# A change to a kernel

A Trainium2 kernel in raw Bass. Each change is traced through the code before it is run; then its result is given, and at the end why.

## The inputs

The reference program's inputs, by name, type and shape:

~~~text
x: float32 [6250, 128]
src: int32 [200000]
dst: int32 [200000]
edge_type_200: int32 [200000]
L0_gnn_emb_rel: float32 [200, 128]
L0_gnn_loop_weight: float32 [128, 128]
L0_gnn_attn_fc_w: float32 [128, 384]
L0_gnn_attn_fc2_w: float32 [1, 128]
L1_gnn_rel_embed: float32 [200, 128]
L1_gnn_W_r1: float32 [128, 128]
L1_gnn_W_sl1: float32 [128, 128]
L1_gnn_W_el1: float32 [128, 128]
L1_gnn_W_r2: float32 [128, 128]
L1_gnn_W_sl2: float32 [128, 128]
L1_gnn_W_el2: float32 [128, 128]
~~~

## The kernel

This version passes the check below. Parts that the changes do not touch are left out, as marked.

~~~python
from contextlib import ExitStack, contextmanager
import concourse.bass as bass
from concourse import mybir
F32 = mybir.dt.float32
BF16 = mybir.dt.bfloat16
I32 = mybir.dt.int32
I16 = mybir.dt.int16
ALU = mybir.AluOpType
ACT = mybir.ActivationFunctionType
AX = mybir.AxisListType.X
P = 128
N, D, R, E = 6250, 128, 200, 200000
R2 = R - P
TN = 125
NT = N // TN
PAIRS = NT // 2
C = 33
HC = C // 2
WIN = C * P
GRAN = 32
EP = 125
EW = E // EP
NS = EW // GRAN
HW = 132
CUTS = ((0, 112), (112, EP))
G = 5
KG = N // G
TG = TN // G
GC = 2
GW = GC * P // GRAN
GB = 128
NGB = -(-KG // GB)
KGP = NGB * GB
HI = NT
CW = G * HI
JB = 5
BT = TG // JB
BCH = JB * GC
HGR = 32
NHG = KGP // HGR
HNODES = HGR * G
XP = 25
NXP = NT // XP
QB = 4
QK = 4
QW = WIN // (QB * QK)
RING = 12
BIG = 1e30
SHIFT = 128.0
NBK = 2
RD = 4
HS = HI + 2
HH = HS // 2
ND3 = 3 * D
SLOPE = (1.0 / 8.0 + 1.0 / 3.0) / 2.0
EPS = 1e-5
NBMAX = -(-E // WIN)
PADW = -(-(NBMAX * WIN) // P) - E // P + 1
PAD = P * PADW
NODST = 16383.0
GRP = 4
NG = -(-C // GRP)
TGRP = 8
NTG = -(-C // TGRP)
L0_LINKS = 37
PIECES = []
for t_ in range(NT - 1):
    for h_ in range(t_ + 1, HI, HH):
        PIECES.append((0, t_, h_, min(h_ + HH, HI)))
LOWER = len(PIECES)
for t_ in range(NT):
    PIECES += [(1, t_, 0, HH), (1, t_, HH, HS)]
PIECES_TO = []
for m_, (k_, t_, h_, e_) in enumerate(PIECES):
    if e_ == (HI if k_ == 0 else HS):
        PIECES_TO.append(m_ + 1)
assert EP * EW == E and NS * GRAN == EW and NT * TN == N and KG * G == N and TG * G == TN and BT * JB == TG
assert QB * QK * QW == WIN and QW % C == 0 and CW <= 256 and NXP * XP == NT and NBMAX * WIN <= E + PAD
SEQ = {}
for k_ in range(QK):
    SEQ["dr", 0, k_] = len(SEQ)
for t_ in range(NT):
    if t_ + 1 < NT:
        for k_ in range(QK):
            SEQ["dr", t_ + 1, k_] = len(SEQ)
    if t_ == 0:
        for b_ in range(NGB):
            SEQ["idx", b_] = len(SEQ)
    for k_ in range(3 * BT):
        SEQ["cnt", t_, k_] = len(SEQ)
class Chain:
    def __init__(self, eng, sem, passed):
        self.passed = passed
        self.eng, self.sem, self.base, self.count = eng, sem, 0, 0
    def link(self, ins):
        ins.then_inc(self.sem, 1)
        self.count += 1
        self.eng.wait_ge(self.sem, self.base + self.count)
    def link_alone(self, ins):
        self.link(ins)
        self.eng.nop().then_inc(self.passed, 1)
    @contextmanager
    def turns(self, turn, each, turns):
        outer = self.base + self.count
        self.base, self.count = outer + turn * each, 0
        yield
        assert self.count == each, (self.count, each)
        self.base, self.count = outer + turns * each, 0
def build(nc, x, src, dst, etype, emb_rel, loop_w, fc_w, fc2_w, rel_emb, W_r, W_sl, W_el, out):
    ctx = ExitStack()
    with ctx:
        def sb(name, shape, dt=F32):
            return ctx.enter_context(nc.sbuf_tensor(name, shape, dt))
        def sem(name):
            return ctx.enter_context(nc.semaphore(name))
        def dram(name, shape, dt):
            return nc.dram_tensor(name, shape, dt, kind="Internal").ap()
        d16, e16 = dram("dst16", (E,), I16), dram("etype16", (E,), I16)
        rec = dram("edge_records", (E // GRAN + 6, 2 * GRAN), F32)
        starts = dram("group_starts", (KGP + 8,), F32)
        drs = dram("edge_terms", (2, 3, WIN), F32)
        counts = dram("counts", (NT, P, HS * TN), BF16)
        x1d = dram("dense_input", (N, D), F32)
        rows0 = dram("rows0", (N, HW), F32)
        srcp, dstp, etp = (dram(n, (E + PAD,), I32) for n in ("src_padded", "dst_padded", "etype_padded"))
        table = [dram("rows_general", (N, HW), F32), dram("rows1", (N, D), F32), dram("rows2", (N, D), F32)]
        AW = 46464
        arena = sb("arena", [P, AW])
        at_ = [0]
        def here(word):
            at_[0] = word
        def carve(shape, dt=F32):
            n = 1
            for d_ in shape[1:]:
                n *= d_
            size = n
            n = n if dt in (F32, I32) else -(-n // 2)
            v_ = arena[:, at_[0]:at_[0] + n]
            at_[0] += n
            assert at_[0] <= AW, at_[0]
            if dt != F32:
# ... lines 142 to 148 left out
        ROWS_AT = at_[0]
        rows = carve([P, 2, C, HW])
        hot = carve([P, RING, P])
        HOTB_AT = at_[0]
        hotb = carve([P, C, P], BF16)
        toh = carve([P, C, R], BF16)
        LIST_AT = at_[0]
# ... lines 156 to 159 left out
        AT_AT = at_[0]
        AT = carve([P, HI, TN], BF16)
        OHM_AT = at_[0]
# ... lines 163 to 182 left out
        IDX_AT = 16000 - 2 * KGP
        SRC_AT = at_[0]
        srcl = carve([P, EW], I32)
        REC_AT = at_[0]
# ... lines 187 to 231 left out
        niso = sb("niso", [P, NT])
        srcw = sb("srcw", [P, 2, C], I32)
        dstw = sb("dstw", [P, 2, C], I32)
        etw = sb("etw", [P, 2, C], I32)
# ... lines 236 to 243 left out
        FS = sb("FS", [P, C])
        LS = sb("LS", [P, C])
# ... lines 246 to 251 left out
        M = sb("M", [P, C])
# ... lines 253 to 257 left out
        XY = sb("XY", [1, 2, P])
# ... lines 259 to 294 left out
        bank = [ctx.enter_context(nc.psum_tensor(f"bank{i}", [P, 512], F32)) for i in range(8)]
# ... lines 296 to 299 left out
        S = {}
# ... lines 301 to 304 left out
        def s(name):
            if name not in S:
                S[name] = s(spare.pop()) if name.startswith("g_") else sem(name)
            return S[name]
        def seq(*key):
            return SEQ[key]
        def every(t, k):
            return t[k * XP:(k + 1) * XP]
# ... lines 313 to 347 left out
        ROWS_STORED = 16 * 2 * NXP
        def sp_fast(sp):
            def load_lists(t):
                first = sp.value_load(plan_i[0:1, t:t + 1], min_val=0, max_val=E - WIN)
                if t >= 2:
                    sp.wait_ge(s("u_done"), t - 1)
                for a, w in ((src, srcw), (dst, dstw), (etype, etw)):
                    sp.dma_start(w[:, t % 2, :], a[bass.ds(first, WIN)].rearrange("(p c) -> p c", c=C)).then_inc(s("ld_w%d" % (t % 2)), 16)
                sp.dma_start(xt[0:TN, t % 3, :], x[t * TN:(t + 1) * TN]).then_inc(s("ld_xt%d" % (t % 3)), 16)
                return first
            def load_wide(t, first):
                if t >= 1:
                    sp.wait_ge(s("pb"), seq("dr", t - 1, QK - 1) + 1)
                for a, w in ((d16, dB), (e16, eB)):
                    sp.dma_start(w[:], a[bass.ds(first, WIN)].partition_broadcast(P)).then_inc(s("ld_wide"), 16)
            def reshape_terms(t):
                sp.wait_ge(s("ev"), seq("dr", t, QK - 1) + 1)
                for b in range(QB):
                    sp.dma_start(drs[t % 2, :, b * QK * QW:(b + 1) * QK * QW], drow[GRAN * b:GRAN * b + 3].rearrange("p k w -> p (k w)"))\
                        .then_inc(s("dr_stored"), 16)
                sp.wait_ge(s("dr_stored"), 16 * QB * (t + 1))
                if t >= 1:
                    sp.wait_ge(s("dr_summed"), t)
                sp.dma_start(drw[:], drs[t % 2].rearrange("j (p c) -> p j c", c=C)).then_inc(s("ld_dr"), 16)
            def store_counts(t):
                sp.wait_ge(s("ev"), seq("cnt", t, 3 * BT - 1) + 1)
                sp.dma_start(counts[t][:, 0:HI * TN], AT[:, :, :].rearrange("p h d -> p (h d)")).then_inc(s("at_stored"), 16)
                sp.wait_ge(s("cte"), 2 * t + 2)
                sp.dma_start(counts[t][:, HI * TN:HS * TN], ctb[:, t % 2, :, :].rearrange("p h d -> p (h d)")).then_inc(s("at_stored"), 16)
            def store_x1(t):
                sp.wait_ge(s("x1_ready"), t + 1)
                sp.dma_start(x1d[t * TN:(t + 1) * TN], yr[0:TN, t % 2, :]).then_inc(s("x1_stored"), 16)
            def load_piece(m):
                k, t, h0, h1 = PIECES[m]
                sp.wait_ge(s("at_stored"), 32 * (t + 1))
                if m >= RD:
                    sp.wait_ge(s("piece_done"), m - RD + 1)
                sp.dma_start(ring[:, m % RD, 0:h1 - h0, :].rearrange("p h d -> p (h d)"), counts[t][:, h0 * TN:h1 * TN])\
                    .then_inc(s("ring%d" % (m % RD)), 16)
            sp.wait_ge(s("pad_ready"), 1)
            sp.dma_start(rec[E // GRAN:E // GRAN + 6], agg2[0:6, 0, 0:2 * GRAN]).then_inc(s("st_rec"), 16)
            f0 = load_lists(0)
            sp.wait_ge(s("st_l16"), 64)
            load_wide(0, f0)
            f1 = load_lists(1)
            load_wide(1, f1)
            reshape_terms(0)
            sp.wait_ge(s("recs_ready"), 1)
            for a, b in CUTS:
                sp.dma_start(rec[0:E // GRAN].rearrange("(p j) r -> p j r", p=EP)[a:b], recs[a:b]).then_inc(s("st_rec"), 16)
            for t in range(NT):
                if t + 2 < NT:
                    f2 = load_lists(t + 2)
                    load_wide(t + 2, f2)
                if t + 1 < NT:
                    reshape_terms(t + 1)
                else:
                    for m in range(RD):
                        load_piece(m)
                if t < NT - 1:
                    store_x1(t)
                store_counts(t)
            store_x1(NT - 1)
            def load_x1(t):
                if t >= 3:
                    sp.wait_ge(s("x1_used"), t - 2)
                sp.dma_start(xt[0:TN, t % 3, :], x1d[t * TN:(t + 1) * TN]).then_inc(s("ld_x1%d" % (t % 3)), 16)
            def store_out(t):
                sp.wait_ge(s("o_ready"), t + 1)
                sp.dma_start(out[t * TN:(t + 1) * TN], yo[0:TN, t % 4, :]).then_inc(s("out%d" % (t % 4)), 16)
            for m in range(RD, LOWER):
                load_piece(m)
            sp.wait_ge(s("x1_stored"), 16 * NT)
            for t in range(3):
                load_x1(t)
            for t in range(NT):
                for m in (LOWER + 2 * t, LOWER + 2 * t + 1):
                    if m >= RD:
                        load_piece(m)
                if t >= 2:
                    store_out(t - 2)
                    if t + 1 < NT:
                        load_x1(t + 1)
            for t in (NT - 2, NT - 1):
                store_out(t)
            for j in range(4):
                sp.wait_ge(s("out%d" % j), 16 * len(range(j, NT, 4)))
        def pool_shared(pool):
            pool.iota(iota_i[:], [[1, 256]], base=0, channel_multiplier=0).then_inc(s("iotas"), 1)
            pool.iota(thr_i[:], [[TN, NT + 1]], base=0, channel_multiplier=0).then_inc(s("iotas"), 1)
            pool.iota(kcol_i[:], [[CW * GB, NGB]], base=0, channel_multiplier=CW).then_inc(s("iotas"), 1)
            pool.iota(pcol_i[:], [[0, 1]], base=0, channel_multiplier=1).then_inc(s("iotas"), 1)
            pool.memset(ident[:], 0.0).then_inc(s("pool_c"), 1)
            pool.memset(tri[:], 0.0).then_inc(s("pool_c"), 1)
            pool.wait_ge(s("pool_c"), 1)
            pool.affine_select(out=ident[:], in_=ident[:], compare_op=ALU.not_equal, fill=1.0, base=0,
                               pattern=[[-1, P]], channel_multiplier=1).then_inc(s("consts"), 1)
            pool.wait_ge(s("pool_c"), 2)
            pool.affine_select(out=tri[:], in_=tri[:], compare_op=ALU.is_ge, fill=1.0, base=0,
                               pattern=[[-1, P]], channel_multiplier=1).then_inc(s("tri_ready"), 1)
            pool.wait_ge(s("ld_dst"), 48)
            pool.tensor_scalar(d16s[0:EP], dall[0:EP], SHIFT, None, ALU.add).then_inc(s("d16_ready"), 1)
            pool.wait_ge(s("ld_et"), 32)
            pool.tensor_scalar(e16s[0:EP], etl[0:EP], SHIFT, None, ALU.add).then_inc(s("e16_ready"), 1)
        def pool_fast(pool):
            pool.wait_ge(s("st_rows"), ROWS_STORED)
            for t in range(NT):
                q = t % 2
                pool.wait_ge(s("ld_w%d" % q), 48 * (t // 2 + 1))
                if t == 1:
                    pool.wait_ge(s("st_rec"), 48)
                    pool.wait_ge(s("gi_ready"), 1)
                    for b in range(NGB):
                        pool.indirect_dma_start(
                            out=recw[:, b, :, :].rearrange("p a b -> p (a b)"), out_offset=None,
                            in_=rec.rearrange("(a j) r -> a j r", j=GW),
                            in_offset=bass.IndirectOffsetOnAxis(ap=gidx[:, b:b + 1], axis=1)).then_inc(s("ld_rec%d" % b), 16)
                if t >= 2:
                    pool.wait_ge(s("acc_c"), C * (t - 1))
                for c in range(C):
                    pool.indirect_dma_start(
                        out=rows[:, q, c, :], out_offset=None, in_=rows0,
                        in_offset=bass.IndirectOffsetOnAxis(ap=srcw[:, q, c:c + 1], axis=0)).then_inc(s("gath%d" % q), 16)
        def act_shared(act):
            for d_, s_ in ((w2[:], fc2_w.rearrange("a k -> k a")), (wfc[:], fc_w),
                           (embr[0:P, 0, :], emb_rel[0:P]), (embr[0:R2, 1, :], emb_rel[P:R]), (wlp[:, 0:D], loop_w)):
                act.dma_start(d_, s_).then_inc(s("ld_att"), 16)
            for d_, s_ in ((relr[0:P, 0, :], rel_emb[0:P]), (relr[0:R2, 1, :], rel_emb[P:R]),
                           (wall[:, 0, 0:D], W_el[0]), (wall[:, 0, D:2 * D], W_sl[0]), (wall[:, 0, 2 * D:ND3], W_r[0]),
                           (wall[:, 1, 0:D], W_el[1]), (wall[:, 1, D:2 * D], W_sl[1]), (wall[:, 1, 2 * D:ND3], W_r[1])):
                act.dma_start(d_, s_).then_inc(s("ld_wgt"), 16)
            for k in range(NXP):
                act.wait_ge(s("ld_x%d" % k), 32)
                act.activation(xs[0:EP, k * XP:(k + 1) * XP, 0:D], xin[0:EP, k * XP:(k + 1) * XP, :], ACT.Copy).then_inc(s("xs_copied"), 1)
        def act_evac(act, n, o, i):
            act.wait_ge(s("pb"), n + 1)
            act.activation(o, i, ACT.Copy).then_inc(s("ev"), 1)
        def act_fast(act):
            def terms(t):
                if t >= 1:
                    act.wait_ge(s("dr_stored"), 16 * QB * t)
                for k in range(QK):
                    n = seq("dr", t, k)
                    act_evac(act, n, drow[0:99, k, :], bank[4 + n % NBK][0:99, 0:QW])
            def types_in(t):
                act.wait_ge(s("ct_ps"), t + 1)
                act.activation(ctd[0:TN, :], bank[3][0:TN, 0:R], ACT.Copy).then_inc(s("ctd_ready"), 1)
            def types(t):
                act.wait_ge(s("ct_done"), t + 1)
                if t >= 2:
                    act.wait_ge(s("at_stored"), 32 * (t - 1))
                    act.wait_ge(s("pd0"), t - 1)
                act.activation(ctb[:, t % 2, 0, :], bank[3][:, 2 * P:2 * P + TN], ACT.Copy).then_inc(s("cte"), 1)
                act.activation(ctb[0:R2, t % 2, 1, :], bank[3][0:R2, 3 * P:3 * P + TN], ACT.Copy).then_inc(s("cte"), 1)
            def batch(t, j):
                if j == 0 and t >= 1:
                    act.wait_ge(s("at_stored"), 32 * t)
                    act.wait_ge(s("pd0"), t)
                for i in range(3):
                    n = seq("cnt", t, 3 * j + i)
                    w = 2 if i < 2 else 1
                    d0 = (j * JB + 2 * i) * G
                    act_evac(act, n, AT[:, :, d0:d0 + w * G], bank[4 + n % NBK][:, 0:w * CW].rearrange("p (d h) -> p h d", h=HI))
            def self_in(t):
                act.wait_ge(s("xT"), t + 1)
                act.activation(nT[:, 0, 0:TN], bank[1][:, 0:TN], ACT.Copy).then_inc(s("xTc"), 1)
            def roots(t):
                act.wait_ge(s("var"), t + 1)
                act.activation(nv[0:TN, 1, :], nv[0:TN, 0, :], ACT.Sqrt).then_inc(s("rs1"), 1)
            def node_t(n):
                act.wait_ge(s("hT"), n + 1)
                if n < NT:
                    act.activation(nT[:, 1, 0:TN], bank[6][:, ND3:ND3 + TN], ACT.Copy).then_inc(s("hTc"), 1)
                else:
                    act.activation(nT[:, n % 2, 0:TN], bank[n % 2][:, 0:TN], ACT.Copy).then_inc(s("hTc"), 1)
            def node_a(k, t):
                n = k * NT + t
                b_ = bank[6] if k == 0 else bank[2 + n % 2]
                act.wait_ge(s("nm"), n + 1)
                act.activation(hs[k][0:TN, t, 0:D], b_[0:TN, 2 * D:ND3], ACT.Copy).then_inc(s("h0"), 1)
                if n >= 2:
                    act.wait_ge(s("res_set"), n - 1)
                act.activation(slt[0:TN, n % 2, :], b_[0:TN, D:2 * D], ACT.Copy, scale=niso[0:TN, t:t + 1]).then_inc(s("h0"), 1)
            def node_b(k, t):
                n = k * NT + t
                act.wait_ge(s("r1"), n + 1)
                act.activation(hs[k][0:TN, t, D:2 * D], tmp[0:TN, n % 2, :], ACT.Copy).then_inc(s("h1"), 1)
            act.wait_ge(s("relT_ps"), 1)
            act.activation(relT[:], bank[2][:, 0:R], ACT.Copy).then_inc(s("relT_c"), 1)
            self_in(0)
            terms(0)
            types_in(0)
            types(0)
            for t in range(NT):
                if t + 1 < NT:
                    self_in(t + 1)
                if t >= 1:
                    node_b(0, t - 1)
                if t == NT - 1:
                    for j in range(BT):
                        batch(t, j)
                act.wait_ge(s("z_ready"), t + 1)
                act.activation(wexp[:, 0:C], z[:, 0:C], ACT.Exp).then_inc(s("w_ready"), 1)
                act.wait_ge(s("w_ready"), t + 1)
                for c in range(C):
                    n = t * C + c
                    if n >= RING:
                        act.wait_ge(s("acc_c"), n - RING + 1)
                    act.activation(hot[:, n % RING, :], hotb[:, c, :], ACT.Copy, scale=wexp[:, c:c + 1]).then_inc(s("wm"), 1)
                if t + 1 < NT:
                    terms(t + 1)
                if t == 0:
                    roots(0)
# ... lines 561 to 569 left out
                elif t < NT - 1:
# ... lines 571 to 579 left out
                    node_a(0, t)
                else:
                    roots(t)
                    node_t(t)
# ... lines 584 to 607 left out
        def pe_fast(pe):
            pe.wait_ge(s("consts"), 2)
            pe.wait_ge(s("ld_wgt"), 16 * 8)
            def self_in(t):
                pe.wait_ge(s("ld_xt%d" % (t % 3)), 16 * (t // 3 + 1))
                if t >= 1:
                    pe.wait_ge(s("self_used"), t)
                pe.transpose(bank[1][:, 0:TN], xt[0:TN, t % 3, :], ident[0:TN, 0:TN]).then_inc(s("xT"), 1)
            def self_out(t):
                pe.wait_ge(s("xTc"), t + 1)
                pe.matmul(bank[1][0:TN, P:P + D + 1], nT[:, 0, 0:TN], wlp[:, 0:D + 1], start=True, stop=True).then_inc(s("self_ps"), 1)
            def before(n):
                if n >= NBK:
                    pe.wait_ge(s("ev"), n - NBK + 1)
                return bank[4 + n % NBK]
            def terms(t):
                pe.wait_ge(s("hotT_ready"), t + 1)
                for k in range(QK):
                    n = seq("dr", t, k)
                    b_ = before(n)
                    for b in range(QB):
                        o = b_[GRAN * b:GRAN * b + 3, 0:QW]
                        cs = slice((b * QK + k) * QW, (b * QK + k + 1) * QW)
                        pe.matmul(o, Zd[0:TN, t % 2, 0:3], hotT[0:TN, cs], start=True, stop=False)
                        pe.matmul(o, Zr[:, 0, 0:3], tohT0[:, cs], start=False, stop=False)
                        r = pe.matmul(o, Zr[0:R2, 1, 0:3], tohT1[0:R2, cs], start=False, stop=True)
                    r.then_inc(s("pb"), 1)
            def types_in(t):
                pe.wait_ge(s("hot_ready"), t + 1)
                if t >= 1:
                    pe.wait_ge(s("cte"), 2 * t)
                for c in range(C):
                    r = pe.matmul(bank[3][0:TN, 0:R], hotb[:, c, 0:TN], toh[:, c, :], start=(c == 0), stop=(c == C - 1))
                r.then_inc(s("ct_ps"), 1)
            def types(t):
                pe.wait_ge(s("ctd_ready"), t + 1)
                pe.matmul(bank[3][:, 2 * P:2 * P + TN], ctd[0:TN, 0:P], identb[0:TN, 0:TN], start=True, stop=True)
                pe.matmul(bank[3][0:R2, 3 * P:3 * P + TN], ctd[0:TN, P:R], identb[0:TN, 0:TN], start=True, stop=True).then_inc(s("ct_done"), 1)
            def degree(t):
                pe.wait_ge(s("cte"), 2 * t + 2)
                o = bank[2][0:TN, D + 2:D + 3]
                pe.matmul(o, ctb[:, t % 2, 0, :], onesb[:, 0:1], start=True, stop=False)
                pe.matmul(o, ctb[0:R2, t % 2, 1, :], onesb[0:R2, 0:1], start=False, stop=True)
            def batch(t, j):
                pe.wait_ge(s("oh"), BT * t + j + 1)
                sl = (BT * t + j) % 2
                for i in range(3):
                    n = seq("cnt", t, 3 * j + i)
                    b_ = before(n)
                    for gi in range(2 * i, min(2 * i + 2, JB)):
                        for c in range(GC):
                            r = pe.matmul(b_[:, (gi - 2 * i) * CW:(gi - 2 * i + 1) * CW], ohl[:, sl, gi * GC + c, :], ohm[:, sl, gi * GC + c, :],
                                          start=(c == 0), stop=(c == GC - 1))
                    r.then_inc(s("pb"), 1)
            def x1_in(t):
                pe.wait_ge(s("x1_ready"), t + 1)
                if t >= 1:
                    pe.wait_ge(s("row_read"), t)
                pe.transpose(bank[6][:, ND3:ND3 + TN], yr[0:TN, t % 2, :], ident[0:TN, 0:TN]).then_inc(s("hT"), 1)
            def x1_node(t):
                pe.wait_ge(s("hTc"), t + 1)
                pe.matmul(bank[6][0:TN, 0:ND3], nT[:, 1, 0:TN], wall[:, 0, :], start=True, stop=True).then_inc(s("nm"), 1)
            def row(t):
                pe.wait_ge(s("ev"), seq("cnt", t, 3 * BT - 1) + 1)
                pe.wait_ge(s("h0"), 2 * t + 2)
                pe.wait_ge(s("hs_ready"), t + 1)
                o = bank[6][0:TN, 0:ND3]
                for h in range(t + 1):
                    pe.matmul(o, AT[0:TN, h, :], hs0[0:TN, h, :], start=(h == 0), stop=False)
                pe.matmul(o, ctb[:, t % 2, 0, :], relW[:, 0, 0, :], start=False, stop=False)
                pe.matmul(o, ctb[0:R2, t % 2, 1, :], relW[0:R2, 0, 1, :], start=False, stop=True).then_inc(s("pd0"), 1)
# ... lines 679 to 690 left out
            for t in range(NT):
                q = t % 2
                if t + 1 < NT:
                    self_in(t + 1)
                else:
                    row(t - 1)
                    for j in range(BT):
# ... lines 698 to 744 left out
            def node_t(t):
                n = NT + t
                pe.wait_ge(s("h_ready"), t + 1)
                pe.transpose(bank[n % 2][:, 0:TN], h1r[0:TN, t % 4, :], ident[0:TN, 0:TN]).then_inc(s("hT"), 1)
            def node_m(t):
                n = NT + t
                pe.wait_ge(s("hTc"), n + 1)
                if t >= 2:
                    pe.wait_ge(s("r1"), n - 1)
                    pe.wait_ge(s("h0"), 2 * (n - 1))
                pe.matmul(bank[2 + n % 2][0:TN, 0:ND3], nT[:, n % 2, 0:TN], wall[:, 1, :], start=True, stop=True).then_inc(s("nm"), 1)
            AMID = {2: (node_t, NT - 3), 3: (node_m, NT - 4), 6: (node_t, NT - 2), 7: (node_m, NT - 3),
                    10: (node_t, NT - 1), 11: (node_m, NT - 2), 15: (node_m, NT - 1)}
            for m, (k, t, h0, h1) in enumerate(PIECES):
                job = t if k == 0 else NT - 1 + t
                first = t + 1 if k == 0 else 0
                last = HI if k == 0 else HS
                o = bank[4 + job % 2][0:TN, 0:ND3]
                if h0 == first and job >= 2:
                    pe.wait_ge(s("sum_read"), job - 1)
                pe.wait_ge(s("ring%d" % (m % RD)), 16 * (m // RD + 1))
                for h in range(h0, h1):
                    if k == 0 and t == 0:
                        if h == 26:
                            x1_in(NT - 1)
                        if h == 34:
                            x1_node(NT - 1)
                        if h == NT - 1:
                            pe.wait_ge(s("hs_ready"), NT)
                    if k == 1 and t == 0:
                        if h in AMID:
                            step, tile = AMID[h]
# ... lines 777 to 779 left out
                    if h < HI:
                        r = pe.matmul(o, ring[0:TN, m % RD, h - h0, :], hs[k][0:TN, h, :], start=(h == first), stop=(h == last - 1))
                    else:
                        n_ = P if h == HI else R2
                        r = pe.matmul(o, ring[0:n_, m % RD, h - h0, :], relW[0:n_, k, h - HI, :], start=False, stop=(h == last - 1))
                r.then_inc(s("piece_done"), 1)
                if h1 == last:
                    if k == 0 and t == 1:
                        row(NT - 1)
                    if k == 0 and t >= 2:
                        node_t(t - 2)
                    if k == 0 and t >= 3:
                        node_m(t - 3)
        def dve_shared(v, link):
# ... lines 794 to 846 left out
            def scores(k):
                v.wait_ge(s("ld_x%d" % k), 32)
                if k >= 1:
                    v.wait_ge(s("s_ready"), k)
                ts = slice(k * XP, (k + 1) * XP)
                link(v.tensor_tensor(prod[0:EP], xin[0:EP, ts, :], vb[0:EP, None, 0:D].broadcast_to([EP, XP, D]), ALU.mult))
                v.tensor_reduce(xs[0:EP, ts, D], prod[0:EP], AX, ALU.add).then_inc(s("s_ready"), 1)
# ... lines 854 to 859 left out
            v.wait_ge(s("ld_tst"), 16)
            v.wait_ge(s("ld_gst"), 32)
            v.wait_ge(s("s_ready"), NXP)
            tcnt, tws = tst[0:1, 0, 0:NT + 1], tst[0:1, 1, 0:NT]
            v.tensor_scalar(gst[:, 2, :], gst[:, 0, :], -1.0, 0.0, ALU.add, ALU.max)
            link(v.tensor_scalar(tws, tcnt[:, 0:NT], -1.0, 0.0, ALU.add, ALU.max))
            v.tensor_scalar(gst[:, 2, :], gst[:, 2, :], float(E // GRAN - GW), None, ALU.min)
            link(v.tensor_scalar(tws, tws, float((E - WIN) // GRAN), None, ALU.min))
            v.tensor_copy(gidx[:], gst[:, 2, :]).then_inc(s("gi_ready"), 1)
            v.tensor_scalar(plan_i[0:1, 0:NT], tws, float(GRAN), None, ALU.mult)
            v.tensor_tensor(gst[:, 1, :], gst[:, 1, :], gst[:, 2, :], ALU.subtract)
            link(v.tensor_tensor(tst[0:1, 2, 0:NT], tcnt[:, 1:NT + 1], tws, ALU.subtract))
            v.tensor_scalar(gst[:, 1, :], gst[:, 1, :], float(GW), None, ALU.is_gt)
            link(v.tensor_scalar(tst[0:1, 2, 0:NT], tst[0:1, 2, 0:NT], float(WIN // GRAN), None, ALU.is_gt))
            link(v.tensor_reduce(vsum[:, 1:2], gst[:, 1, :], AX, ALU.add))
            link(v.tensor_reduce(okf[0:1, 0:1], tst[0:1, 2, 0:NT], AX, ALU.add))
            v.nop().then_inc(s("bad_ready"), 1)
            v.wait_ge(s("bad_ps"), 1)
            link(v.tensor_reduce(okf[0:1, 1:2], bank[2][0:1, 128:130], AX, ALU.add))
            link(v.tensor_tensor(okf[0:1, 2:3], okf[0:1, 0:1], okf[0:1, 1:2], ALU.add))
            v.tensor_scalar(ok_i[:], okf[0:1, 2:3], 0.0, None, ALU.is_equal).then_inc(s("ok_ready"), 1)
        def dve_fast(v, link):
            for k in range(2):
                v.wait_ge(s("relW_ps"), k + 1)
                for h, n_ in ((0, P), (1, R2)):
                    w = bank[4 + k][0:n_, h * D:(h + 1) * D]
                    parts = [relW[0:n_, k, h, j * D:(j + 1) * D] for j in range(3)]
                    link(v.tensor_copy(parts[0], w))
                    link(v.tensor_tensor(tmp[0:n_, h, :], w, parts[0], ALU.subtract))
                    link(v.tensor_copy(parts[1], tmp[0:n_, h, :]))
                    link(v.tensor_tensor(parts[2], tmp[0:n_, h, :], parts[1], ALU.subtract))
            v.nop().then_inc(s("relW_used"), 1)
            v.wait_ge(s("consts"), 2)
            v.tensor_copy(identb[:], ident[:])
            def split(col, parts, n_):
                link(v.tensor_copy(parts[:, 0:1], col))
                link(v.tensor_tensor(dpart[0:n_, 0:1], col, parts[:, 0:1], ALU.subtract))
                link(v.tensor_copy(parts[:, 1:2], dpart[0:n_, 0:1]))
                return v.tensor_tensor(parts[:, 2:3], dpart[0:n_, 0:1], parts[:, 1:2], ALU.subtract)
            for h, n_ in ((0, P), (1, R2)):
                link(v.tensor_tensor(tmp[0:n_, h, :], embr[0:n_, h, :], vb[0:n_, 2 * D:ND3], ALU.mult))
                link(v.tensor_reduce(dpart[0:n_, 1:2], tmp[0:n_, h, :], AX, ALU.add))
                link(split(dpart[0:n_, 1:2], Zr[0:n_, h, 0:3], n_))
            def matches(out_, list_, two):
                shape = [P, WIN // 2, 2]
                return v.tensor_tensor(out_.rearrange("p (j t) -> p j t", t=2), list_.rearrange("p (j t) -> p j t", t=2),
                                       two[:, None, :].broadcast_to(shape), ALU.is_equal)
            def prepare_wide(t):
                v.wait_ge(s("self_ps"), t + 1)
                if t >= 2:
                    v.wait_ge(s("hT"), t - 1)
                    v.wait_ge(s("x1_stored"), 16 * (t - 1))
                v.tensor_tensor(yr[0:TN, t % 2, :], xt[0:TN, t % 3, :], bank[1][0:TN, P:P + D], ALU.add)
                split(bank[1][0:TN, P + D:P + D + 1], Zd[0:TN, t % 2, 0:3], TN).then_inc(s("self_used"), 1)
                v.wait_ge(s("ld_wide"), 32 * (t + 1))
                link(v.tensor_scalar(rowd[:], dB[0:1, :].rearrange("a (p c) -> a c p", c=C)[:, 0:C:C - 1, :], -BIG, None, ALU.mult))
                v.tensor_tensor(rowl[0:1, 0:P - 1], rowd[0:1, 0, 1:P], rowd[0:1, 1, 0:P - 1], ALU.subtract)
                link(v.tensor_tensor(XY[0:1, 0, :], rowd[0:1, 1, :], rowd[0:1, 0, :], ALU.subtract))
                v.tensor_tensor(full[0:1, 0, 1:P], rowl[0:1, 0:P - 1], XY[0:1, 0, 1:P], ALU.add)
                link(v.tensor_tensor(full[0:1, 1, 0:P - 1], rowl[0:1, 0:P - 1], XY[0:1, 0, 0:P - 1], ALU.add))
                matches(hotT, dB, thrq[:, 2 * t:2 * t + 2])
                matches(tohT0, eB, thrq[:, 2 * NT:2 * NT + 2])
                matches(tohT1, eB, thrq[:, 2 * NT + 2:2 * NT + 4]).then_inc(s("hotT_ready"), 1)
            def paired(hot_, col2, n_):
                w = hot_.shape[-1]
                shape = [P, n_, w // 2, 2]
                return v.tensor_tensor(hot_.rearrange("p c (j t) -> p c j t", t=2),
                                       iotap[:, 0:w].rearrange("p (j t) -> p j t", t=2)[:, None, :, :].broadcast_to(shape),
                                       col2[:, :, None, :].broadcast_to(shape), ALU.is_equal)
            def prepare_edges(t):
                q = t % 2
                v.wait_ge(s("ld_w%d" % q), 48 * (t // 2 + 1))
                v.tensor_scalar(dl2[:], dstw[:, q, :][:, :, None].broadcast_to([P, C, 2]), thr[:, t:t + 1], None, ALU.subtract)
                v.tensor_copy(et2[:], etw[:, q, :][:, :, None].broadcast_to([P, C, 2]))
                link(v.tensor_scalar(dstB[:], dstw[:, q, :], -BIG, None, ALU.mult))
                if t >= 1:
                    v.wait_ge(s("wm"), C * t)
                    v.wait_ge(s("ct_done"), t)
                paired(hotb, dl2, C)
                paired(toh, et2, C).then_inc(s("hot_ready"), 1)
                v.tensor_tensor(Kx[:, 1:C], dstB[:, 1:C], dstB[:, 0:C - 1], ALU.subtract)
                v.tensor_scalar(FS[:], dstB[:], dstB[:, 0:1], None, ALU.subtract)
                link(v.tensor_scalar(LS[:], dstB[:], dstB[:, C - 1:C], -1.0, ALU.subtract, ALU.mult))
            def terms(t):
                v.wait_ge(s("ld_dr"), 16 * (t + 1))
                link(v.tensor_tensor(dr[:], drw[:, 0, :], drw[:, 1, :], ALU.add))
                v.tensor_tensor(dr[:], dr[:], drw[:, 2, :], ALU.add).then_inc(s("dr_summed"), 1)
            def weights(t):
                q = t % 2
                v.wait_ge(s("dr_summed"), t + 1)
                v.wait_ge(s("gath%d" % q), 16 * C * (t // 2 + 1))
                v.tensor_tensor(u[:], rows[:, q, :, D], dr[:], ALU.add).then_inc(s("u_done"), 1)
                v.wait_ge(s("u_done"), t + 1)
                link(v.tensor_tensor_scan(lf[:], Kx[:, 0:C], u[:], 0.0, ALU.add, ALU.max))
                v.tensor_tensor_scan(lm_in[:, ::-1], Kx[:, C:0:-1], lf[:, ::-1], 0.0, ALU.add, ALU.max).then_inc(s("th_ready"), 1)
                v.scalar_tensor_tensor(le[:], u[:], 0.01, u[:], ALU.mult, ALU.max)
                if 1 <= t < NT - 1:
                    node_in(0, t - 1)
                v.wait_ge(s("th_ps"), t + 1)
                v.tensor_tensor_scan(XY[0:1, 0, :], full[0:1, 0, :], bank[0][0:1, 0:P], 0.0, ALU.add, ALU.max)
                link(v.tensor_tensor_scan(XY[0:1, 1, ::-1], full[0:1, 1, ::-1], bank[0][0:1, P:2 * P][:, ::-1], 0.0, ALU.add, ALU.max))
                v.tensor_tensor(cfb[0:1, 0, 1:P], XY[0:1, 0, 0:P - 1], rowl[0:1, 0:P - 1], ALU.add)
                v.tensor_tensor(cfb[0:1, 1, 0:P - 1], XY[0:1, 1, 1:P], rowl[0:1, 0:P - 1], ALU.add).then_inc(s("cf_ready"), 1)
                if 1 <= t < NT - 1:
                    node_out(0, t - 1)
                v.wait_ge(s("cf_ps"), t + 1)
                link(v.tensor_copy(cc[:], bank[0][:, 2 * P:2 * P + 2]))
                link(v.scalar_tensor_tensor(M[:], FS[:], cc[:, 0:1], lm_in[:], ALU.add, ALU.max))
                link(v.scalar_tensor_tensor(M[:], LS[:], cc[:, 1:2], M[:], ALU.add, ALU.max))
                link(v.scalar_tensor_tensor(M[:], M[:], 0.01, M[:], ALU.mult, ALU.max))
                v.tensor_tensor(z[:, 0:C], le[:], M[:], ALU.subtract).then_inc(s("z_ready"), 1)
            def finalize(t):
                a, yt = bank[2], yr[0:TN, t % 2, :]
                v.wait_ge(s("acc_c"), C * (t + 1))
                v.tensor_scalar(iso[0:TN, t:t + 1], a[0:TN, D + 1:D + 2], 0.5, None, ALU.is_lt)
                v.tensor_scalar(niso[0:TN, t:t + 1], a[0:TN, D + 1:D + 2], 0.5, None, ALU.is_ge)
                v.tensor_scalar(nv[0:TN, 0, 1:2], a[0:TN, D + 2:D + 3], 1.0, None, ALU.max)
                link(v.tensor_scalar(fin[0:TN, 0:1], a[0:TN, D + 1:D + 2], 0.5, None, ALU.max))
                link(v.reciprocal(fin[0:TN, 2:3], fin[0:TN, 0:1]))
                v.scalar_tensor_tensor(yt, a[0:TN, 0:D], fin[0:TN, 2:3], yt, ALU.mult, ALU.add).then_inc(s("fin"), 1)
                v.wait_ge(s("fin"), t + 1)
                link(v.scalar_tensor_tensor(yt, xt[0:TN, t % 3, :], iso[0:TN, t:t + 1], yt, ALU.mult, ALU.add))
                link(v.bn_stats(stat[0:TN, :], yt))
                link(v.bn_aggr(mv[0:TN, t, :], stat[0:TN, :]))
                v.tensor_scalar(nv[0:TN, 0, 0:1], mv[0:TN, t, 1:2], EPS, None, ALU.add).then_inc(s("var"), 1)
            def normalise(t):
                yt = yr[0:TN, t % 2, :]
                v.wait_ge(s("rs1"), t + 1)
                v.reciprocal(norm[0:TN, t:t + 1], nv[0:TN, 1, 1:2])
                link(v.reciprocal(nv[0:TN, 2, 0:1], nv[0:TN, 1, 0:1]))
                v.tensor_scalar(yt, yt, mv[0:TN, t, 0:1], nv[0:TN, 2, 0:1], ALU.subtract, ALU.mult).then_inc(s("x1_ready"), 1)
            def node_in(k, t):
                n = k * NT + t
                b_ = bank[6] if k == 0 else bank[2 + n % 2]
                v.wait_ge(s("nm"), n + 1)
                v.wait_ge(s("h0"), 2 * n + 2)
                v.scalar_tensor_tensor(acc[0:TN, t, :], b_[0:TN, 0:D], iso[0:TN, t:t + 1], slt[0:TN, n % 2, :], ALU.mult, ALU.add)\
                    .then_inc(s("res_set"), 1)
                if n >= 2:
                    v.wait_ge(s("hs_ready"), n - 1)
                v.tensor_tensor(tmp[0:TN, n % 2, :], b_[0:TN, 2 * D:ND3], hs[k][0:TN, t, 0:D], ALU.subtract).then_inc(s("r1"), 1)
            def node_out(k, t):
                n = k * NT + t
                v.wait_ge(s("h1"), n + 1)
                v.tensor_tensor(hs[k][0:TN, t, 2 * D:ND3], tmp[0:TN, n % 2, :], hs[k][0:TN, t, D:2 * D], ALU.subtract)\
                    .then_inc(s("hs_ready"), 1)
            def row_sum(t):
                v.wait_ge(s("pd0"), t + 1)
                v.wait_ge(s("res_set"), t + 1)
                a, n_ = acc[0:TN, t, :], norm[0:TN, t:t + 1]
                link(v.scalar_tensor_tensor(a, bank[6][0:TN, 0:D], n_, a, ALU.mult, ALU.add))
                link(v.scalar_tensor_tensor(a, bank[6][0:TN, D:2 * D], n_, a, ALU.mult, ALU.add))
                v.scalar_tensor_tensor(a, bank[6][0:TN, 2 * D:ND3], n_, a, ALU.mult, ALU.add).then_inc(s("row_read"), 1)
            def batch(t, j):
                n = BT * t + j
                if j == 0:
                    for kind in range(2):
                        r = v.tensor_copy(idx2[:, t % 2, kind, :].rearrange("p (g c t) -> p g c t", c=GC, t=2),
                                          idx[:, t * TG:(t + 1) * TG, kind * GC:(kind + 1) * GC][:, :, :, None].broadcast_to([P, TG, GC, 2]))
                    link(r)
                if n >= 2:
                    v.wait_ge(s("pb"), seq("cnt", (n - 2) // BT, 3 * ((n - 2) % BT) + 2) + 1)
                c0 = j * BCH * 2
                for kind, o in ((0, ohm), (1, ohl)):
                    r = paired(o[:, n % 2, :, :], idx2[:, t % 2, kind, c0:c0 + BCH * 2].rearrange("p (c t) -> p c t", t=2), BCH)
                r.then_inc(s("oh"), 1)
            def records():
                v.wait_ge(s("st_l16"), 64)
                v.wait_ge(s("ld_src"), 32)
                a, b, c, i_ = qf[0:EP], lo[0:EP], off[0:EP], srcl[0:EP]
                link(v.tensor_scalar(a, i_, 1.0 / TN, -0.496, ALU.mult, ALU.add))
                link(v.tensor_copy(q_i[0:EP], a))
                link(v.tensor_copy(a, q_i[0:EP]))
                link(v.scalar_tensor_tensor(b, a, -float(TN), i_, ALU.mult, ALU.add))
                link(v.tensor_scalar(c, b, 0.0, None, ALU.is_lt))
                link(v.tensor_tensor(a, a, c, ALU.subtract))
                link(v.tensor_scalar(c, b, float(TN), None, ALU.is_ge))
                link(v.tensor_tensor(a, a, c, ALU.add))
                v.scalar_tensor_tensor(recs[0:EP, :, GRAN:2 * GRAN], a.rearrange("p (j r) -> p j r", r=GRAN), -float(TN),
                                       i_.rearrange("p (j r) -> p j r", r=GRAN), ALU.mult, ALU.add)
                v.scalar_tensor_tensor(recs[0:EP, :, 0:GRAN], dall[0:EP].rearrange("p (j r) -> p j r", r=GRAN), float(HI),
# ... lines 1041 to 1046 left out
            for t in range(NT):
# ... lines 1048 to 1059 left out
                if t == 0:
                    finalize(0)
                    prepare_edges(1)
                    for b in range(NGB):
# ... lines 1064 to 1066 left out
                        for m in range(2):
                            w = recw[:, b, :, m * GRAN:(m + 1) * GRAN]
                            o = recc[:, b % 2, m, :].rearrange("p (j r) -> p j r", r=GRAN)
                            r = v.tensor_scalar(o, w, kcol[:, b:b + 1], None, ALU.subtract) if m == 0 else v.tensor_copy(o, w)
                        r.then_inc(s("recc_ready"), 1)
                    v.wait_ge(s("ev"), seq("idx", NGB - 1) + 1)
# ... lines 1073 to 1075 left out
                elif more:
# ... lines 1077 to 1083 left out
                    for j in range(3, BT):
                        batch(t, j)
                else:
                    finalize(t)
                    normalise(t)
# ... lines 1089 to 1092 left out
            def layer_sum(job, t, o):
                b_, n_ = bank[4 + job % 2], norm[0:TN, t:t + 1]
                v.wait_ge(s("piece_done"), PIECES_TO[job])
                link(v.scalar_tensor_tensor(o, b_[0:TN, 0:D], n_, acc[0:TN, t, :], ALU.mult, ALU.add))
                link(v.scalar_tensor_tensor(o, b_[0:TN, D:2 * D], n_, o, ALU.mult, ALU.add))
                v.scalar_tensor_tensor(o, b_[0:TN, 2 * D:ND3], n_, o, ALU.mult, ALU.add).then_inc(s("sum_read"), 1)
                v.wait_ge(s("sum_read"), job + 1)
            for t in range(NT + 3):
                if t < NT:
# ... lines 1102 to 1104 left out
                    if t < NT - 1:
# ... lines 1106 to 1108 left out
                        v.scalar_tensor_tensor(o, o, SLOPE, o, ALU.mult, ALU.max).then_inc(s("h_ready"), 1)
                    else:
                        v.wait_ge(s("row_read"), NT)
                        v.scalar_tensor_tensor(o, acc[0:TN, t, :], SLOPE, acc[0:TN, t, :], ALU.mult, ALU.max).then_inc(s("h_ready"), 1)
# ... lines 1113 to 1116 left out
            def normalised(t):
                yt = yo[0:TN, t % 4, :]
                v.wait_ge(s("rs2"), t + 1)
                link(v.reciprocal(rstd[0:TN, t:t + 1], rstd[0:TN, t:t + 1]))
                v.tensor_scalar(yt, yt, mv[0:TN, t, 0:1], rstd[0:TN, t:t + 1], ALU.subtract, ALU.mult).then_inc(s("o_ready"), 1)
# ... lines 1122 to 1173 left out
        def g_tile(t_, i):
            return t_[:, bass.ds(i, 1), :].rearrange("p a f -> p (a f)")
        def sp_general(sp):
            sp.wait_ge(s("g_start"), 1)
# ... lines 1178 to 1192 left out
            def lists(b, *pairs):
                for a, w in pairs:
                    sp.dma_start(w[:, 0, :], a[bass.ds(b * WIN, WIN)].rearrange("(p c) -> p c", c=C)).then_inc(s("g_win"), 16)
            with sp.Fori(0, NT) as i:
                with sp.Fori(0, NBMAX) as b:
                    sp.wait_ge(s("g_freec"), i * NBMAX + b + 1)
                    lists(b, (dstp, dstw), (etp, etw))
            for k in range(3):
# ... lines 1201 to 1203 left out
                with sp.Fori(0, NBMAX) as b:
                    sp.wait_ge(s("g_free%d" % k), b + 1)
                    lists(b, (srcp, srcw), (dstp, dstw), (etp, etw))
            with sp.Fori(0, NT) as i:
                sp.wait_ge(s("g_freex"), i + 1)
                sp.dma_start(agg2[0:TN, 0, :], table[1][bass.ds(i * TN, TN)]).then_inc(s("g_win"), 16)
            sp.wait_ge(s("g_out"), 1)
            sp.dma_start(out.rearrange("(t p) f -> p t f", p=TN), g_acc[0:TN, :, 0:D]).then_inc(s("out_stored"), 16)
            sp.wait_ge(s("out_stored"), 16)
        def pool_general(pool):
# ... lines 1214 to 1218 left out
            for k in range(3):
                pool.wait_ge(s("g_st%d" % k), 16)
                w = HW if k == 0 else D
                with pool.Fori(0, NBMAX) as b:
                    pool.wait_ge(s("g_go"), 1)
                    pool.sem_clear(s("g_go"))
                    for c in range(C):
                        pool.indirect_dma_start(
                            out=g_rows[:, c, 0:w], out_offset=None, in_=table[k],
                            in_offset=bass.IndirectOffsetOnAxis(ap=srcw[:, 0, c:c + 1], axis=0)).then_inc(s("g_gath%d" % k), 16)
        def act_general(act):
            def nodes(k):
                with act.Fori(0, NT) as i:
                    act.wait_ge(s("g_tp%d" % k), i + 1)
                    act.activation(nT[:, 0, :], bank[0][:, 0:P], ACT.Copy).then_inc(s("g_xt%d" % k), 1)
            nodes(0)
            with act.Fori(0, NT) as i:
# ... lines 1236 to 1240 left out
                act.sem_clear(s("g_er"))
                act.activation(g_erT[:, bass.ds(i * TN, TN)], bank[5][:, 2 * P:2 * P + TN], ACT.Copy).then_inc(s("g_ed"), 1)
            with act.Fori(0, NBMAX) as b:
                with act.Fori(0, NT) as i:
# ... lines 1245 to 1277 left out
            def nodes(k, rhs, width):
                with pe.Fori(0, NT) as i:
                    pe.wait_ge(s("g_sg%d" % k), i + 1)
                    pe.transpose(bank[0][:, 0:P], slt[:, 0, :], ident[:]).then_inc(s("g_tp%d" % k), 1)
                    pe.wait_ge(s("g_xt%d" % k), i + 1)
                    pe.matmul(bank[1][:, 0:width], nT[:, 0, :], rhs, start=True, stop=True).then_inc(s("g_mp%d" % k), 1)
# ... lines 1284 to 1349 left out
        def dve_general(v):
            gc = [0]
            def link(ins):
                ins.then_inc(s("g_seq"), 1)
                gc[0] += 1
                v.wait_ge(s("g_seq"), gc[0])
            def turn_over(*names):
                for n_ in names:
                    v.sem_clear(s("g_" + n_))
                v.sem_clear(s("g_seq"))
                gc[0] = 0
# ... lines 1361 to 1388 left out
            with v.Fori(0, NT) as i:
                v.tensor_copy(slt[:, 0, :], g_xs[:, bass.ds(i, 1), 0:D].rearrange("p a f -> p (a f)")).then_inc(s("g_sg0"), 1)
                v.wait_ge(s("g_mp0"), i + 1)
                v.tensor_tensor(g_tile(g_res, i), g_xs[:, bass.ds(i, 1), 0:D].rearrange("p a f -> p (a f)"), bank[1][:, 0:D], ALU.add)
                v.tensor_copy(g_tile(g_ssd, i), bank[1][:, D:D + 2])
                v.tensor_copy(g_xs[:, bass.ds(i, 1), D:D + 1].rearrange("p a f -> p (a f)"), bank[1][:, D:D + 1]).then_inc(s("g_nd"), 1)
            v.wait_ge(s("g_nd"), NT)
            v.tensor_reduce(g_small[:, 0:1], g_ssd[:, :, 0], AX, ALU.min).then_inc(s("g_low"), 1)
# ... lines 1397 to 1409 left out
            with v.Fori(0, NT) as i:
                one = bass.ds(i, 1)
                link(v.memset(g_cacc[:], 0.0))
                turn_over()
# ... lines 1414 to 1438 left out
            with v.Fori(0, NBMAX) as b:
# ... lines 1440 to 1455 left out
                with v.Fori(0, NT) as i:
                    one = bass.ds(i, 1)
                    mrun, bt = g_mrun[:, one], g_ssd[:, one, 1:2].rearrange("p a f -> p (a f)")
                    acc = g_acc[:, one, 0:D + 2].rearrange("p a f -> p (a f)")
# ... lines 1460 to 1472 left out
                    def max_of(o, top):
                        link(v.scalar_tensor_tensor(t0, top, low1, bt, ALU.add, ALU.add))
                        link(v.scalar_tensor_tensor(o, t0, 0.01, t0, ALU.mult, ALU.max))
# ... lines 1476 to 1501 left out
            with v.Fori(0, NT) as i:
                one = bass.ds(i, 1)
                a = lambda f0, f1: g_acc[:, one, f0:f1].rearrange("p a f -> p (a f)")
                link(v.tensor_tensor(fin[:, 3:4], a(D + 1, D + 2), iso[:, one], ALU.add))
# ... lines 1506 to 1515 left out
            def layer_norm(k):
                v.wait_ge(s("rs"), 2 if k == 0 else 3)
                if k == 0:
                    v.reciprocal(norm[0:TN], norm[0:TN])
                link(v.reciprocal(rstd[0:TN], rstd[0:TN]))
                turn_over()
                with v.Fori(0, NT) as i:
                    one = bass.ds(i, 1)
                    a = g_acc[0:TN, one, 0:D].rearrange("p a f -> p (a f)")
                    v.tensor_scalar(a, a, mv[0:TN, one, 0:1].rearrange("p a f -> p (a f)"), rstd[0:TN, one],
                                    ALU.subtract, ALU.mult).then_inc(s("g_ns1") if k == 0 else s("g_fin"), 1)
            layer_norm(0)
            v.wait_ge(s("g_ns1"), NT)
            for k in (1, 2):
                with v.Fori(0, NT) as i:
                    one = bass.ds(i, 1)
                    v.tensor_copy(slt[:, 0, :], g_acc[:, one, 0:D].rearrange("p a f -> p (a f)")).then_inc(s("g_sg%d" % k), 1)
                    v.wait_ge(s("g_mp%d" % k), i + 1)
# ... lines 1534 to 1540 left out
                with v.Fori(0, NBMAX) as b:
# ... lines 1542 to 1546 left out
                    with v.Fori(0, NT) as i:
                        one = bass.ds(i, 1)
                        a = g_acc[:, one, 0:D].rearrange("p a f -> p (a f)")
                        link(v.tensor_scalar(FS[:], dstw[:, 0, :], thr[:, one], None, ALU.subtract))
# ... lines 1551 to 1558 left out
                with v.Fori(0, NT) as i:
                    one = bass.ds(i, 1)
                    if k == 2:
                        v.nop().then_inc(s("g_freex"), 1)
                    link(v.tensor_copy(g_agg[:], g_acc[:, one, 0:D].rearrange("p a f -> p (a f)")))
                    v.nop().then_inc(s("g_fd"), 1)
                    v.wait_ge(s("g_fT"), 1)
                    link(v.tensor_tensor(g_sT[:, 0:TN], bank[5][:, 0:TN], g_erT[:, bass.ds(i * TN, TN)], ALU.add))
                    v.nop().then_inc(s("g_fs"), 1)
                    v.wait_ge(s("g_fo"), 1)
# ... lines 1569 to 1571 left out
                    if k == 1:
                        link(v.scalar_tensor_tensor(yt, o0, SLOPE, o0, ALU.mult, ALU.max))
                    else:
                        link(v.scalar_tensor_tensor(o1, o0, SLOPE, o0, ALU.mult, ALU.max))
                        v.wait_ge(s("g_win"), 16)
# ... lines 1577 to 1590 left out
        def _(sp):
            sp_shared(sp)
            sp.wait_ge(s("ok_ready"), 1)
            ok = sp.value_load(ok_i[0:1, 0:1], min_val=0, max_val=1)
            with sp.If(ok):
                sp_fast(sp)
            with sp.Else():
                sp_general(sp)
        @block.gpsimd
        def _(pool):
            pool_shared(pool)
            pool.wait_ge(s("ok_ready"), 1)
            ok = pool.value_load(ok_i[0:1, 0:1], min_val=0, max_val=1)
            with pool.If(ok):
                pool_fast(pool)
            with pool.Else():
                pool_general(pool)
        @block.scalar
        def _(act):
            act_shared(act)
            act.wait_ge(s("ok_ready"), 1)
            ok = act.value_load(ok_i[0:1, 0:1], min_val=0, max_val=1)
            with act.If(ok):
                act_fast(act)
            with act.Else():
                act_general(act)
        @block.tensor
        def _(pe):
            pe_shared(pe)
            pe.wait_ge(s("ok_ready"), 1)
            ok = pe.value_load(ok_i[0:1, 0:1], min_val=0, max_val=1)
            with pe.If(ok):
                pe_fast(pe)
            with pe.Else():
                pe_general(pe)
        @block.vector
        def _(v):
            ch = Chain(v, s("dve_seq"), s("dve_passed"))
            dve_shared(v, ch.link)
            v.wait_ge(s("ok_ready"), 1)
            ok = v.value_load(ok_i[0:1, 0:1], min_val=0, max_val=1)
            with v.If(ok):
                dve_fast(v, ch.link)
            with v.Else():
                dve_general(v)
_INS = ['x', 'src', 'dst', 'edge_type_200', 'L0_gnn_emb_rel', 'L0_gnn_loop_weight', 'L0_gnn_attn_fc_w', 'L0_gnn_attn_fc2_w',
        'L1_gnn_rel_embed', 'L1_gnn_W_r1', 'L1_gnn_W_sl1', 'L1_gnn_W_el1', 'L1_gnn_W_r2', 'L1_gnn_W_sl2', 'L1_gnn_W_el2']
def kernel(**inputs):
# ... lines 1639 to 1644 left out
    for name in _INS:
        v = _np.ascontiguousarray(inputs[name])
        arrays[f"in_{name}_dram"] = v
        a[name] = nc.dram_tensor(f"in_{name}_dram", v.shape, _mybir.dt.from_np(v.dtype), kind="ExternalInput").ap()
    out = nc.dram_tensor("out_0_dram", (N, D), F32, kind="ExternalOutput").ap()
# ... lines 1650 to 1656 left out
~~~

## The check

Each version is built for the chip and then run in the instruction-level simulator with its race detector on. The run must end, and the outputs must be finite and agree with the reference within bounds. A version can fail by a data race, a semaphore race, a deadlock, NaN or inf, wrong values, a read of memory that it has not written, or a refusal by the build. The simulator fills memory that was never written with NaN and refuses most reads of bytes that still belong to an earlier tile.

## Change 1, to the kernel above

~~~diff
--- before.py
+++ after.py
@@ -48,6 +48,8 @@
 BIG = 1e30
 SHIFT = 128.0
 NBK = 2
+PACE = 6
+PACED = -(-C // PACE)
 RD = 4
 HS = HI + 2
 HH = HS // 2
@@ -465,9 +467,14 @@
                 if t >= 2:
                     pool.wait_ge(s("acc_c"), C * (t - 1))
                 for c in range(C):
+                    paced = c % PACE == 0
+                    n = t * PACED + c // PACE
+                    if paced and n >= 1:
+                        pool.wait_ge(s("paced"), 16 * n)
                     pool.indirect_dma_start(
                         out=rows[:, q, c, :], out_offset=None, in_=rows0,
-                        in_offset=bass.IndirectOffsetOnAxis(ap=srcw[:, q, c:c + 1], axis=0)).then_inc(s("gath%d" % q), 16)
+                        in_offset=bass.IndirectOffsetOnAxis(ap=srcw[:, q, c:c + 1], axis=0))\
+                        .then_inc(s("paced") if paced else s("gath%d" % q), 16)
         def act_shared(act):
             for d_, s_ in ((w2[:], fc2_w.rearrange("a k -> k a")), (wfc[:], fc_w),
                            (embr[0:P, 0, :], emb_rel[0:P]), (embr[0:R2, 1, :], emb_rel[P:R]), (wlp[:, 0:D], loop_w)):
@@ -947,7 +954,8 @@
             def weights(t):
                 q = t % 2
                 v.wait_ge(s("dr_summed"), t + 1)
-                v.wait_ge(s("gath%d" % q), 16 * C * (t // 2 + 1))
+                v.wait_ge(s("gath%d" % q), 16 * (C - PACED) * (t // 2 + 1))
+                v.wait_ge(s("paced"), 16 * PACED * (t + 1))
                 v.tensor_tensor(u[:], rows[:, q, :, D], dr[:], ALU.add).then_inc(s("u_done"), 1)
                 v.wait_ge(s("u_done"), t + 1)
                 link(v.tensor_tensor_scan(lf[:], Kx[:, 0:C], u[:], 0.0, ALU.add, ALU.max))
~~~

### Trace

1. The hunks, in order.
 - Constants: `PACE = 6` and `PACED = -(-C // PACE)`, placed after `NBK = 2`.
 - `pool_fast`: every sixth row gather increments a new semaphore `paced` instead of `gath0`/`gath1`. Before it, Pool waits `paced >= 16 * n`. The destination `rows[:, q, c, :]`, source `rows0` and index `srcw[:, q, c:c + 1]` are unchanged.
 - `weights` on the Vector engine: the wait on `gath%d` shrinks to `16 * (C - PACED) * (t // 2 + 1)`, and a wait on `paced` at `16 * PACED * (t + 1)` is added.

2. Constants. `C = 33` is defined earlier in the file, so `PACED = 6`. The paced columns are c = 0, 6, 12, 18, 24, 30, which is six, with c // 6 = 0..5. The other 27 columns match `C - PACED = 27`. The local names `paced` and `n` replace nothing else that the printed `pool_fast` uses.

3. Can Pool block for ever on `paced`? At t = 0, c = 0, n = 0 and no wait is issued. At c = 6, n = 1 it waits for 16, and c = 0 has already been issued. At c = 30, n = 5 it waits for 80, after five paced gathers. At t = 1, c = 0, n = 6 it waits for 96, with six issued. At t = 25, c = 12, n = 152 it waits for 2432, with 25·6 + 2 = 152 issued. At t = 49, c = 30, n = 299 it waits for 4784, with 299 issued. Each value is exactly the full sum of gathers already on the queue, and an issued DMA needs no later instruction in order to finish.

4. Can different increments meet a `paced` wait? The Trainium skill's DMA page warns that two DMAs in flight on one semaphore can fill each other's counts, because each DMA posts up to sixteen separate increments. Here gather n + 1 is issued only after `pool.wait_ge(s("paced"), 16 * n)` in its own numbering, which means all earlier paced gathers have posted in full. At most one is in flight, so 16·n can be reached in only one way. That wait line closes the question.

5. Vector side, `paced`. For t = 0 it waits for 96, for t = 1 for 192, for t = 25 for 2496, and for t = 49 for 4800. The total issued is 50·6·16 = 4800. Could tile t + 1's c = 0 help to reach tile t's value? Pool issues it only after `paced >= 96 * (t + 1)`, which is the same value, so no.

6. Vector side, `gath`. Per tile there are 27·16 = 432 increments. For t = 0 the wait on `gath0` is 432, for t = 2 it is 864, and for t = 49 on `gath1` it is 432·25 = 10800, the total over 25 odd tiles. Many of these are in flight together, but the wait is for the whole sum. Can tile t + 2 add early? Pool passes `pool.wait_ge(s("acc_c"), C * (t - 1))` first. For t = 2 this requires 33 accumulations of tile 0. Accumulation uses `hot`, which Activation makes after `z_ready`, and `weights(0)` raises `z_ready` after both of its waits. The increments of t + 2 therefore come after the wait of t.

7. Who relies on all 33 gathers having landed? `u` reads `rows[:, q, :, D]` after both waits. `load_lists(t)` overwrites `srcw` after `u_done >= t - 1`, and that increment is on the instruction following both waits, so paced index columns are covered too. The PE lines that read `rows` for accumulation are left out (698 to 744). The printed chain `z_ready`, `w_ready`, `wm` stands after both waits. An unseen wait on `gath` is not assumed.

8. Does the slower Pool stream close a cycle? At t = 1 Pool waits for `st_rec` 48 and `gi_ready`, which depend on SP and on earlier Vector work, before the new wait at n = 6. That wait needs only gather c = 30 of tile 0. The `acc_c` wait precedes c = 0 as before. No engine that Pool waits for needs a gather held behind a later `paced` value. Tile t's gathers need only `ld_w` and tile t - 2's accumulation.

9. Resource. `s("paced")` takes one more semaphore through `sem(name)`, since it does not begin with `g_`. The skill gives 256 per NeuronCore, of which some are reserved. The printed fast and shared names come to somewhere above a hundred, and `g_` names reuse others through `spare`. The exact total cannot be formed with lines left out, but one more likely stays below the limit on what is printed. The general branch never touches `paced`. The gather's operands are unchanged.

10. Weighing. No printed fault survives. The riskiest new access is the Vector read of paced columns of `rows` in `weights`. It is closed by `v.wait_ge(s("paced"), 16 * PACED * (t + 1))` together with Pool's one-at-a-time pacing. The forecast is a pass, with the small remaining doubt lying in unseen semaphore totals and unseen `gath` waits.

Verdict before the run: it passes the check (chance of passing: 94 in 100).

### Result

The version passed the check. It also gave the right result on a Trainium2 chip.

## Why change 1 passed

A near version failed with a semaphore race:

~~~text
SemaphoreRace: Pool (I-2738) waits for semaphore $166 gath0 >= 16, which can be met by Pool (I-2720) (incremented it to 16) and also by Pool (I-2735) (incremented it to 96): on hardware the wait may pass after either.
~~~

From that version to this one:

~~~diff
--- before.py
+++ after.py
@@ -49,5 +49,6 @@
 SHIFT = 128.0
 NBK = 2
-AHEAD = 6
+PACE = 6
+PACED = -(-C // PACE)
 RD = 4
 HS = HI + 2
@@ -467,9 +468,12 @@
                     pool.wait_ge(s("acc_c"), C * (t - 1))
                 for c in range(C):
-                    if c >= AHEAD and c % 3 == 0:
-                        pool.wait_ge(s("gath%d" % q), 16 * (C * (t // 2) + c - AHEAD + 1))
+                    paced = c % PACE == 0
+                    n = t * PACED + c // PACE
+                    if paced and n >= 1:
+                        pool.wait_ge(s("paced"), 16 * n)
                     pool.indirect_dma_start(
                         out=rows[:, q, c, :], out_offset=None, in_=rows0,
-                        in_offset=bass.IndirectOffsetOnAxis(ap=srcw[:, q, c:c + 1], axis=0)).then_inc(s("gath%d" % q), 16)
+                        in_offset=bass.IndirectOffsetOnAxis(ap=srcw[:, q, c:c + 1], axis=0))\
+                        .then_inc(s("paced") if paced else s("gath%d" % q), 16)
         def act_shared(act):
             for d_, s_ in ((w2[:], fc2_w.rearrange("a k -> k a")), (wfc[:], fc_w),
@@ -951,5 +955,6 @@
                 q = t % 2
                 v.wait_ge(s("dr_summed"), t + 1)
-                v.wait_ge(s("gath%d" % q), 16 * C * (t // 2 + 1))
+                v.wait_ge(s("gath%d" % q), 16 * (C - PACED) * (t // 2 + 1))
+                v.wait_ge(s("paced"), 16 * PACED * (t + 1))
                 v.tensor_tensor(u[:], rows[:, q, :, D], dr[:], ALU.add).then_inc(s("u_done"), 1)
                 v.wait_ge(s("u_done"), t + 1)
~~~

The easiest place to break is a wait inside the gather loop on a semaphore that several gathers in flight share. The near version did this: at tile 0, c = 6 its line `pool.wait_ge(s("gath%d" % q), 16 * (C * (t // 2) + c - AHEAD + 1))` asks for 16, after six gathers (c = 0 to 5) have been issued on `gath0`, 96 in all. The message names I-2720, which took it to 16, and I-2735, which took it to 96; likely these are c = 0 and c = 5. The rule behind the message is that an increment which the wait does not count must be ordered after the wait or after the increments that it counts. The Trainium skill's DMA page gives the mechanism: engines finish independently, so two DMAs in flight on one semaphore can fill each other's counts.

Here `paced = c % PACE == 0` moves every sixth gather to `paced`, and `pool.wait_ge(s("paced"), 16 * n)` before it asks for the full sum of all earlier paced gathers. At most one is in flight, so only it can complete the value. The other 27 columns keep `gath%d`, which only Vector waits on in the printed lines, at the full sum 432 per tile. The next same-parity tile is held behind `acc_c`. The two Vector waits cover all 33 columns.

The trace in hindsight. The forecast was right. Step 4 decided it: each wait on `paced` is the full sum, with one gather in flight; steps 5 and 6 close Vector's two waits. Recounted, 2432, 4784, 2496, 4800, 432 and 10800 hold. Step 8 is false in "Tile t's gathers need only `ld_w` and tile t - 2's accumulation": all also stand behind `pool.wait_ge(s("st_rows"), ROWS_STORED)`, those from tile 1 on behind `st_rec` and `gi_ready`, and behind earlier `paced` values. None forms a cycle in the printed lines. Step 9's count of the printed names, above a hundred, holds. Its claim that the general branch never touches `paced` rested partly on left-out lines, as did step 7's PE order. The pass settles the build's semaphore space and the fast path for the checked input.

To carry over. When a change throttles DMA issue by waiting on a semaphore, check that each wait asks for the full sum of everything issued on it so far, or that each increment it does not count is ordered after the wait or after the increments it counts, and that the consumer's waits still add up to every gather.
